# A change to a kernel

A Trainium2 kernel in raw Bass. Each change is traced through the code before it is run; then its result is given, and at the end why.

## The inputs

From the reference program:

~~~python
kernel_name = 'mk_adaln_d1_jaxref_r4_33bfbf'
_drawn_inputs = setup_inputs
def setup_inputs(seed: int=0):
    np.random.seed(seed)
    _w = jnp.asarray
    def _L0_attn_setup():
        import jax, jax.numpy as jnp
        import numpy as np
        EPS = 1.1920929e-07
        def _rms(x):
            return x * jax.lax.rsqrt(jnp.mean(x * x, axis=-1, keepdims=True) + EPS)
        key = jax.random.key(seed)
        k0, k1, k2, k3 = jax.random.split(key, 4)
        B, S, D, DFF = (4, 512, 512, 2048)
        x = jax.random.normal(k0, (B, S, D), dtype=jnp.float32)
        w_qkv = jax.random.normal(k1, (3 * D, D), dtype=jnp.float32) * 0.02
        w_swiglu = jax.random.normal(k2, (2 * DFF, D), dtype=jnp.float32) * 0.02
        w_out = jax.random.normal(k3, (D, DFF), dtype=jnp.float32) * 0.02
        return {'x': x, 'w_qkv': w_qkv, 'w_swiglu': w_swiglu, 'w_out': w_out}
    _L0_attn_in = _L0_attn_setup()
    def _L0_ffn_setup():
        import jax, jax.numpy as jnp
        import numpy as np
        K = 2
        def gelu(v):
            return jax.nn.gelu(v, approximate=False)
        key = jax.random.key(seed)
        ks = jax.random.split(key, 10)
        B, S, D, H, E = (4, 512, 512, 256, 8)
        SH = 2 * H
        u = lambda k_, shape, b: jax.random.uniform(k_, shape, jnp.float32, -b, b)
        return {'x': jax.random.normal(ks[0], (B, S, D), jnp.float32), 'gate_w': u(ks[1], (D, E), 1.0 / D), 'w1': u(ks[2], (E, D, H), 1.0 / D), 'b1': u(ks[3], (E, H), 1.0 / np.sqrt(D)), 'w2': u(ks[4], (E, H, D), 1.0 / H), 'b2': u(ks[5], (E, D), 1.0 / np.sqrt(H)), 'shared_w1': u(ks[6], (D, SH), 1.0 / D), 'shared_b1': u(ks[7], (SH,), 1.0 / np.sqrt(D)), 'shared_w2': u(ks[8], (SH, D), 1.0 / SH), 'shared_b2': u(ks[9], (D,), 1.0 / np.sqrt(SH))}
    _L0_ffn_in = _L0_ffn_setup()
    _L0_c = _w((lambda *s: np.random.randn(*s).astype(np.float32) * 0.05)(2, 512))
    _L0_wmod = _w((lambda *s: np.random.randn(*s).astype(np.float32) * 0.05)(512, 6 * 512) * 512 ** (-0.5))
    _d = {'L0_attn_x': _L0_attn_in['x'], 'L0_attn_w_qkv': _L0_attn_in['w_qkv'], 'L0_attn_w_swiglu': _L0_attn_in['w_swiglu'], 'L0_attn_w_out': _L0_attn_in['w_out'], 'L0_ffn_gate_w': _L0_ffn_in['gate_w'], 'L0_ffn_w1': _L0_ffn_in['w1'], 'L0_ffn_b1': _L0_ffn_in['b1'], 'L0_ffn_w2': _L0_ffn_in['w2'], 'L0_ffn_b2': _L0_ffn_in['b2'], 'L0_ffn_shared_w1': _L0_ffn_in['shared_w1'], 'L0_ffn_shared_b1': _L0_ffn_in['shared_b1'], 'L0_ffn_shared_w2': _L0_ffn_in['shared_w2'], 'L0_ffn_shared_b2': _L0_ffn_in['shared_b2'], 'L0_c': _L0_c, 'L0_wmod': _L0_wmod}
    _x0 = _d['L0_attn_x']
    _d['L0_attn_x'] = jax.random.normal(jax.random.fold_in(jax.random.key(seed), 1), (2, 2048, 512), dtype=_x0.dtype)
    del _x0
    return _d
def setup_inputs(seed=0):
    import zlib
    import numpy as np
    out = dict(_drawn_inputs(seed))
    spreads = {}
    factors = {'L0_attn_w_qkv': 8.0,
     'L0_attn_w_swiglu': 8.0,
     'L0_attn_w_out': 8.0,
     'L0_ffn_gate_w': 170.887,
     'L0_ffn_w1': 200.0,
     'L0_ffn_b1': 200.0,
     'L0_ffn_w2': 187.852,
     'L0_ffn_b2': 200.0,
     'L0_ffn_shared_w1': 200.0,
     'L0_ffn_shared_b1': 200.0,
     'L0_ffn_shared_w2': 200.0,
     'L0_ffn_shared_b2': 200.0}
    for name, (base, spread) in spreads.items():
        noise = np.random.default_rng([zlib.crc32(name.encode()), seed]).standard_normal(out[name].shape)
        drawn = base * np.exp(spread * noise) if base else spread * noise
        out[name] = jnp.asarray(drawn.astype(out[name].dtype))
    for name, factor in factors.items():
        out[name] = (out[name] * factor).astype(out[name].dtype)
    return out
~~~

## The kernel

This version passes the check below. Parts that the changes do not touch are left out, as marked.

~~~python
from collections import namedtuple
from contextlib import ExitStack
import math
import concourse.bass as bass
from concourse import mybir
F32 = mybir.dt.float32
F32R = mybir.dt.float32r
I32 = mybir.dt.int32
U32 = mybir.dt.uint32
ALU = mybir.AluOpType
ACT = mybir.ActivationFunctionType
AX_X = mybir.AxisListType.X
P = 128
TT = 512
LN_EPS = 1e-05
# ... lines 16 to 18 left out
RSQRT_MAGIC = 0x5F3759DF
EXP_LN_SET = "natural_log_exp_and_others"
SILU_SET = "silu_and_others"
GELU_SET = "gelu_and_others"
KB = 1024
# ... lines 24 to 27 left out
def build(nc, x_tok, c, wmod, w_qkv, w_swi, w_sh, w_exp, b1s, b1r, b2p, b2s, gate_w, ident, tri, rank, tokid, ebase,
          thr, jota, steps, dues, jcol_in, list0, zrows, out):
    N, D = x_tok.shape
    NT = N // TT
    NC = D // P
    NB_SEQ = c.shape[1] // NC
    T_SEQ = NT // NB_SEQ
    E = gate_w.shape[1] // NC
    NSUB = TT // P
    NG = N // P
    G_SEQ = NG // NB_SEQ
    H = b1r.shape[1] // E
    HC = H // P
    QKV_W = NC * P
    SWI_W = w_swi.shape[2]
    CHW = NC * TT
    LAST = NT - 1
    NB = w_swi.shape[0] // 2
    NB_S = w_sh.shape[0]
    MOE_W = w_sh.shape[2]
# ... lines 48 to 55 left out
    QKV0, B0, C0, S0, R0 = 0, 4, 12, 20, 24
# ... lines 57 to 67 left out
    with ctx:
        def at(name, kb, shape, dt=F32):
            return nc.alloc_sbuf_tensor_at(name, shape, dt, offset=BASE + int(kb * KB))
        def sem(name):
            return ctx.enter_context(nc.semaphore(name))
        def sems(suffix, names):
            return namedtuple("Sems", names)(*[sem(f"{n}_{suffix}") for n in names.split()])
        w_blk = at("w_blk", 32, [P, NB, 2, SWI_W], F32R)
        w_shr = at("w_shr", 96, [P, NB_S, 2, MOE_W], F32R)
        w_all = at("w_all", 0, [P, E * EXP_W], F32R)
        e_t, W_t, kv_sum, den_t = [[at(f"{n}{i}", 4 * k + 2 * i, [P, D]) for i in range(2)]
                                   for k, n in enumerate(("e_t", "W_t", "kv_sum", "den_t"))]
        rec_t = at("rec_t", 16, [P, D])
        y_t = [at(f"y_t{i}", 18 + 2 * i, [P, D]) for i in range(3)]
        w_t, kv_t = [[at(f"{n}{i}", 24 + 4 * k + 2 * i, [P, D]) for i in range(2)] for k, n in enumerate(("w_t", "kv_t"))]
        c_b = at("c_b", 0, [P, NC * NB_SEQ, P])
        hT = at("hT", 0, [P, CHW])
        hrow = at("hrow", 8, [P, NSUB, D])
        cb1, sbb, gbb, gb_t = [at(n, 24 + 2 * i, [P, D]) for i, n in enumerate(("cb1", "sbb", "gbb", "gb_t"))]
        tab_g = at("tab_g", 16, [P, NSLOT, E])
        tab_h = at("tab_h", 18.25, [P, NSLOT, E])
# ... lines 89 to 94 left out
        raw = [at(f"raw{i}", 128 + 6 * i, [P, SWI_W]) for i in range(2)]
# ... lines 96 to 99 left out
        xr = at("xr", 164, [P, 2 * NSUB, D])
        xc_hi = at("xc_hi", 180, [P, 2, D], F32R)
        xc_lo = at("xc_lo", 184, [P, 2, D], F32R)
# ... lines 103 to 109 stand in the diff
        s_t = at("s_t", 176, [P, 2, TT])
        s_hi = at("s_hi", 180, [P, 3, TT], F32R)
        s_lo = at("s_lo", 186, [P, 3, TT], F32R)
        ga_t = [at(f"ga_t{q}", 192 + 2 * q, [P, D]) for q in range(NB_SEQ)]
# ... lines 114 to 138 left out
        def sm(name, shape, dt=F32):
            n = 4
            for s in shape[1:]:
                n *= s
            t = nc.alloc_sbuf_tensor_at(name, shape, dt, offset=BASE + small[0])
            small[0] += (n + 31) // 32 * 32
            assert small[0] <= SIZE
            return t
# ... lines 147 to 150 left out
        due_t = at("due_t", 198.875, [P, 3, NSLOT], I32)
        mean_w = sm("mean_w", [P, P])
        tri_t = sm("tri_t", [P, P])
        ident_t = sm("ident_t", [P, P])
        tab_at = small[0]
        tab = nc.alloc_sbuf_tensor_at("tab", [P, 2, NSLOT], I32, offset=BASE + tab_at)
        c_t = sm("c_t", [P, NC * NB_SEQ])
        c_e = sm("c_e", [P, NC * NB_SEQ])
# ... lines 159 to 164 stand in the diff
        ms_a = sm("ms_a", [P, 2, 2])
        sd_a = sm("sd_a", [P, 2, 2])
        rk_a = sm("rk_a", [P, 2, 2])
        u_a = sm("u_a", [P, 2])
        a_a = sm("a_a", [P, 2])
        y0_a = sm("y0_a", [P, 2])
        b_a = sm("b_a", [P, 2])
        eps_t = sm("eps_t", [P, 3])
        eps_ln, eps_rms, seed_shift = eps_t[:, 0:1], eps_t[:, 1:2], eps_t[:, 2:3]
        gw_t = sm("gw_t", [P, NC * E])
        rank_t = sm("rank_t", [P, E])
# ... lines 176 to 181 left out
        var_t = sm("var_t", [P, NSUB])
        half_t = sm("half_t", [P, NSUB], I32)
        rstd = sm("rstd", [P, NSUB])
        sqv = sm("sqv", [P, NSUB])
# ... lines 186 to 188 left out
        m1, m2, fst, th = [sm(n, [P, NSUB]) for n in ("m1", "m2", "fst", "th")]
        pos_f = sm("pos_f", [P, NT * NSUB, 2])
        pos = sm("pos", [P, NSUB * 2], U32)
        dues_t = at("dues_t", 27, [P, 3, NSLOT])
        jcol = sm("jcol", [P, 1])
        blk_t = sm("blk_t", [P, 1], U32)
        pay = sm("pay", [P, NSUB, 2, 2])
        lg_rows = at("lg_rows", 196, [E, TT])
        nt_e = sm("nt_e", [P, E])
        cum_e = sm("cum_e", [P, E])
        bank = [ctx.enter_context(nc.psum_tensor(f"bank{i}", [P, TT], F32)) for i in range(8)]
# ... lines 200 to 218 stand in the diff
        n2 = sems("norm_2", "h_ok x1_ok tr_ok hT_ok logit_mm rows_ok lt_mm d_ok th_ok mask_ok rk_mm pos_ok gt_ok gt_tr gr_ok "
                         "cnt_mm tab_ok")
        lst_st = sem("lst_st")
        b_in, tb_in, gs_in = sem("b_in"), sem("tb_in"), sem("gs_in")
        b2_ok, g_st = sem("b2_ok"), sem("g_st")
        gi_in, gin_ok = sem("gi_in"), sem("gin_ok")
        lb_in, lb_tr, lb_ok = sem("lb_in"), sem("lb_tr"), sem("lb_ok")
        rw_in = [sem(f"rw_in{i}") for i in range(NR)]
        NA = 2
        sc_st = [sem(f"sc_st{i}") for i in range(NA)]
        settled, sc_go = sem("settled"), sem("sc_go")
        rt = sems("routed", "tr_ok xh_ok xl_ok up u1_ok u_ok gl_ok gt_ok gh_ok gl_lo dn og_ok gr_ok o_ok")
        PASS = {"b": 0, "c": 1, "s": 2}
        def ch(t, m):
            return t[:, m * TT:(m + 1) * TT]
        def rows(t):
            return t[:, :].rearrange("p (c n) -> p c n", c=NC)
# ... lines 236 to 243 stand in the diff
                return w_swi[j], w_blk[:, p, 0, :], w_blk[:, p, 1, :], SWI_W
            if i < R0:
                j = i - S0
                return w_sh[j], w_shr[:, j, 0, :], w_shr[:, j, 1, :], MOE_W
            e, part = (i - R0) // 2, (i - R0) % 2
            n = H if part == 0 else D
# ... lines 250 to 255 stand in the diff
        block = ctx.enter_context(nc.Block())
# ... lines 257 to 267 stand in the diff
                sp.dma_start(wmod_t[k % 3][:, :], wmod[MOD_ORDER[k]]).then_inc(wmod_in[k % 3], 16)
            def store_mod(k):
                sp.wait_ge(mod_row, k - 1)
                sp.dma_start(mod_dram[MOD_ORDER[k]], wmod_t[k % 3][0:NB_SEQ, 0:D]).then_inc(mod_st, 16)
            def store_y(g):
                sp.wait_ge(a.y_ok, g + 1)
                if g > 0:
                    sp.wait_ge(y_st, 16 * g)
                t, n = g // NSUB, g % NSUB
# ... lines 277 to 289 stand in the diff
            sp.wait_ge(gain_ok, NB_SEQ)
            sp.wait_ge(shift_ok, NB_SEQ)
            for q in range(NB_SEQ):
                sp.dma_start(mod_dram[V_CA, q:q + 1, :], gain_a[q][0:1, :]).then_inc(mod_st, 16)
                sp.dma_start(mod_dram[V_SA, q:q + 1, :], shift_a[q][0:1, :]).then_inc(mod_st, 16)
            sp.wait_ge(mod_mm, 4)
            load_wmod(3)
            load_wmod(4)
            for g in range(NG):
                if g + 2 * NSUB < NG:
                    sp.wait_ge(a.tr_ok, g + 1)
                    sp.wait_ge(xa_in, 16 * (2 + g))
                    sp.dma_start(xr[:, g % (2 * NSUB):g % (2 * NSUB) + 1, :],
                                 rows_of(g + 2 * NSUB)).then_inc(xa_in, 16)
# ... lines 304 to 307 left out
                if g == 3:
                    sp.wait_ge(mod_st, 16 * (2 * NB_SEQ + 2))
# ... lines 310 to 312 left out
                if g == 12:
                    sp.dma_start(list_dram, list0).then_inc(pad_st, 16)
                    sp.dma_start(h_dram[N:N + PADS, :], zrows).then_inc(pad_st, 16)
                    for dst, src in ((gw_t, gate_w), (b1s_t, b1s), (rank_t, rank), (tokid_t, tokid), (ebase_t, ebase)):
                        sp.dma_start(dst[:, :], src).then_inc(const_in, 16)
                if g == NG - 4:
                    sp.wait_ge(mod_st, 16 * (2 * NB_SEQ + 4))
                    sp.wait_ge(y_st, 16 * NSUB)
                    sp.dma_start(x_t[:, :], y_dram[0]).then_inc(x_in, 16)
            def load_r(src, t):
                sp.dma_start(r_t[:, :, :], tokens(src, t)).then_inc(r_in, 16)
# ... lines 324 to 430 left out
            for j in range(1, NSLOT):
                for d in range(1, NA):
                    if j >= d:
                        due = sp.value_load(due_t[0:1, d - 1, j:j + 1], min_val=16, max_val=16 * NSLOT)
                        sp.wait_ge(sc_st[(j - d) % NA], due)
                        sp.sem_inc(settled)
                if j >= NA:
                    sp.wait_ge(sc_st[j % NA], 16 * (j // NA))
                sp.sem_inc(sc_go)
            for s, n in ((y_st, 16 * NG), (pad_st, 32), (mod_st, 16 * (2 * NB_SEQ + 4)), (hT_st, 16 * NT), (x1_st, 16 * NT), (r_st, 16 * NT), (g_st, 16 * NT),
# ... lines 441 to 444 left out
        @block.gpsimd
        def _(pool):
# ... lines 447 to 453 stand in the diff
                if i >= R0:
                    src = src.rearrange("p (m n) -> p m n", n=hi.shape[2])
                nc.gpsimd.tensor_scalar(hi, src, 1.0, 1.0, ALU.mult, ALU.mult).then_inc(w_hi_ok, 1)
                pool.wait_ge(w_hi_ok, i + 1)
                nc.gpsimd.tensor_tensor(lo, src, hi.bitcast(F32), ALU.subtract).then_inc(w_ok, 1)
            def fetch(i):
                pool.wait_ge(w_ok, i - 1)
                src, _, _, n = piece_of(i)
                pool.dma_start(raw[i % 2][:, 0:n] if i < S0 else raw_4[i % 2][:, :], src).then_inc(raw_sw[i % 2], 16)
            pool.wait_ge(w_ok, B0)
            for i in range(B0, B0 + 2):
# ... lines 465 to 469 left out
            pool.wait_ge(a.mm, 3 * NG)
# ... lines 471 to 555 left out
        def _(pe):
# ... lines 557 to 570 left out
            def modulate(dst, k, lhs):
                pe.wait_ge(wmod_in[k % 3], 16 * (k // 3 + 1))
                for m in range(NC):
                    ins = nc.tensor.matmul(dst, lhs(m), wmod_t[k % 3][:, m * D:(m + 1) * D], start=(m == 0),
                                           stop=(m == NC - 1))
                ins.then_inc(mod_mm, 1)
            bank_w, bank_e, bank_kv, bank_h = bank[0:4]
            def turn_group(g):
                pe.wait_ge(a.h_ok, g + 1)
                if g > 0:
                    pe.wait_ge(a.lo_ok, g)
                if 3 <= g < 7:
                    pe.wait_ge(mod_row, g - 2)
                for m in range(NC):
                    ins = nc.tensor.transpose(bank_h[:, m * P:(m + 1) * P], xr[:, g % (2 * NSUB), m * P:(m + 1) * P],
                                              ident_t[:, :])
                ins.then_inc(a.tr_ok, 1)
            def project(g, k):
                i = 3 * g + k
                if k == 0:
                    pe.wait_ge(a.lo_ok, g + 1)
                if i >= 4:
                    g4, k4 = (i - 4) // 3, (i - 4) % 3
                    if k4 == 2:
# ... lines 595 to 605 stand in the diff
                ins.then_inc(a.mm, 1)
            def sums(g):
                pe.wait_ge(a.we_ok, 2 * g + 2)
                if g > 0:
                    pe.wait_ge(a.den_ok, g)
                for m in range(NC):
                    at_ = slice(m * P, (m + 1) * P)
                    ins = nc.tensor.matmul(bank_w[:, at_], w_t[g % 2][:, at_], tri_t[:, :], start=True, stop=True)
                ins.then_inc(a.cum, 1)
# ... lines 615 to 617 left out
                ins.then_inc(a.cum, 1)
                pe.wait_ge(a.kv_ok, g + 1)
                if g > 0:
                    pe.wait_ge(a.sum_ok, g)
                for m in range(NC):
                    at_ = slice(m * P, (m + 1) * P)
                    ins = nc.tensor.matmul(bank_kv[:, at_], kv_t[g % 2][:, at_], tri_t[:, :], start=True, stop=True)
                ins.then_inc(a.cum, 1)
            def same_rows(q):
                return lambda m: c_b[:, m * NB_SEQ + q, :]
# ... lines 628 to 646 stand in the diff
                if 1 <= g < 5:
                    pe.wait_ge(a.lo_ok, g + 2)
                    modulate(bank_h[0:NB_SEQ, :], g + 1, lambda m: c_t[:, m * NB_SEQ:(m + 1) * NB_SEQ])
            def up2(p, t, s):
                f = ffn[p]
                w = w_blk[:, place(s), :, :]
                if t == 0:
                    pe.wait_ge(w_ok, (B0 if p == "b" else C0) + s + 1)
                first = NC * (NT * PASS[p] + t) if s == 0 else None
                for half in range(2):
# ... lines 657 to 660 left out
                    from_x(bank[4 + o % 3][:, :], w, half * QKV_W, first if half == 0 else None).then_inc(f.up, 1)
            def up1(t, s):
                f = ffn["s"]
                if t == 0:
                    pe.wait_ge(w_ok, S0 + s + 1)
                if s >= 2:
                    pe.wait_ge(f.act_ok, NB_S * t + s - 1)
                from_x(bank[4 + s % 2][:, :], w_shr[:, s, :, :], 0, NC * (NT * PASS["s"] + t) if s == 0 else None).then_inc(f.up, 1)
            def down(p, t, s, w, col, nb):
# ... lines 670 to 672 left out
                for g in range(NSUB):
                    if s == 0:
# ... lines 675 to 678 left out
                        elif g == 0:
                            pe.wait_ge(a.den_ok, NG)
# ... lines 681 to 780 left out
            def slot_down(j, at_e):
# ... lines 782 to 786 left out
                for m in range(HC):
                    tok = slice(m * P, (m + 1) * P)
                    hi = w_all[:, bass.ds(at_e + 2 * MOE_W + m * 2 * D, D)]
                    lo = w_all[:, bass.ds(at_e + 2 * MOE_W + m * 2 * D + D, D)]
# ... lines 791 to 841 left out
            for j in range(NSLOT):
# ... lines 843 to 848 left out
                slot_down(j, at_e[j])
                if j + 3 < NSLOT:
# ... lines 851 to 858 stand in the diff
                n_chain[0] += 1
                ins.then_inc(act_chain, 1)
                act.wait_ge(act_chain, n_chain[0])
            def split(ready, count):
# ... lines 863 to 875 stand in the diff
                    act.wait_ge(a.mm, 3 * (g - 1))
                nc.scalar.activation(xc_hi[:, g % 2, :], bank[3][:, :], ACT.Copy).then_inc(a.hi_ok, 1)
            def square_h(g):
                act.wait_ge(a.h_ok, g + 1)
# ... lines 880 to 885 stand in the diff
                act.wait_ge(a.ms_ok, 2 * g + k)
                nc.scalar.activation(junk[1][:, :], bank[4 + i % 4][:, :], ACT.Square,
                                     accum_out=ms_a[:, g % 2, k:k + 1]).then_inc(a.ms_ok, 1)
            def seed(g):
                act.wait_ge(a.ms_ok, 2 * g + 2)
                act.wait_ge(a.r_ok, g // NSUB + 1)
                then(nc.scalar.activation(sd_a[:, g % 2, :], ms_a[:, g % 2, :], ACT.Ln, bias=eps_rms,
                                          scale=r2_a[:, g // NSUB % 2, g % NSUB:g % NSUB + 1]))
                nc.scalar.activation(sd_a[:, g % 2, :], sd_a[:, g % 2, :], ACT.Exp, scale=-0.5).then_inc(a.seed_ok, 1)
            def exponential(g, k, dst):
                i = 3 * g + k
                act.wait_ge(a.rk_ok, g + 1)
                if g >= 2:
                    act.wait_ge(a.cum, 3 * (g - 2) + k + 1)
                    act.wait_ge(a.kv_ok, g - 1)
                nc.scalar.activation(dst[g % 2][:, :], bank[4 + i % 4][:, :], ACT.Exp,
                                     scale=rk_a[:, g % 2, k:k + 1]).then_inc(a.we_ok, 1)
            def sum_kv(g):
                act.wait_ge(a.cum, 3 * (g + 1))
                act.wait_ge(a.sum_ok, g)
                if g >= 2:
                    act.wait_ge(a.y_ok, g - 1)
                if g % G_SEQ == 0:
                    ins = nc.scalar.activation(kv_sum[g % 2][:, :], bank[2][:, :], ACT.Copy)
                else:
                    for m in range(NC):
                        at_ = slice(m * P, (m + 1) * P)
                        ins = nc.scalar.activation(kv_sum[g % 2][:, at_], bank[2][:, at_], ACT.Identity,
                                                   bias=kv_sum[(g - 1) % 2][:, (m + 1) * P - 1:(m + 1) * P])
                ins.then_inc(a.sum_ok, 1)
            def reciprocal(g):
                act.wait_ge(a.den_ok, g + 1)
                act.wait_ge(a.y_ok, g)
                then(nc.scalar.activation(rec_t[:, :], den_t[g % 2][:, :], ACT.Ln, scale=SEED_SCALE))
                nc.scalar.activation(rec_t[:, :], rec_t[:, :], ACT.Exp, scale=-1.0,
                                     bias=seed_shift).then_inc(a.rec_ok, 1)
# ... lines 922 to 944 stand in the diff
                exponential(g, 1, e_t)
                if g >= 1:
                    sum_kv(g - 1)
                    reciprocal(g - 1)
                if 1 <= g < 5:
                    take_row(g + 1)
                if g == NG - 2:
                    split(x_in, 16)
            def block_bc(p, t, s):
                f = ffn[p]
                act.wait_ge(f.up, 2 * (NB * t + s) + 1)
                nc.scalar.activation(act_t[:, s % 2, :], bank[4 + 2 * s % 3][:, :], ACT.Silu).then_inc(f.act_ok, 1)
                act.wait_ge(f.s_ok, NB * t + s + 1)
                nc.scalar.activation(s_hi[:, s % 3, :], s_t[:, s % 2, :], ACT.Copy).then_inc(f.sh_ok, 1)
            def block_s(t, s):
# ... lines 960 to 963 left out
                nc.scalar.activation(s_t[:, s % 2, :], bank[4 + s % 2][:, :], ACT.Gelu,
                                     bias=b1s_t[:, s:s + 1]).then_inc(f.act_ok, 1)
# ... lines 966 to 968 left out
                nc.scalar.activation(s_hi[:, (NB_S * t + s) % 3, :], s_t[:, s % 2, :], ACT.Copy).then_inc(f.sh_ok, 1)
            def take_hT(u, g):
                act.wait_ge(n2.tr_ok, NSUB * u + g + 1)
# ... lines 972 to 974 left out
                nc.scalar.activation(rows(hT)[:, :, g * P:(g + 1) * P],
                                     norm_bank(u)[:, :].rearrange("p (m n) -> p m n", m=NC), ACT.Copy).then_inc(n2.hT_ok, 1)
            def take_logits(u):
                act.wait_ge(n2.logit_mm, u + 1)
                nc.scalar.activation(lg_rows[:, :], norm_bank(u)[0:E, :], ACT.Copy).then_inc(n2.rows_ok, 1)
# ... lines 980 to 1058 left out
            def slot_o(j):
# ... lines 1060 to 1062 left out
                nc.scalar.activation(p_t[j % 2][:, :], bank_o[j % 2][:, :], ACT.Copy,
                                     scale=gate_t[:, j:j + 1]).then_inc(rt.og_ok, 1)
# ... lines 1065 to 1080 left out
        def _(dve):
# ... lines 1082 to 1086 left out
            def then(ins):
                n_chain[0] += 1
                ins.then_inc(dve_chain, 1)
                dve.wait_ge(dve_chain, n_chain[0])
            dve.wait_ge(c_exp, 1)
            then(nc.vector.tensor_scalar(c_e[:, :], c_e[:, :], 1.0, None, ALU.add))
            then(nc.vector.reciprocal(c_e[:, :], c_e[:, :]))
            nc.vector.tensor_tensor(c_t[:, :], c_t[:, :], c_e[:, :], ALU.mult).then_inc(c_silu, 1)
# ... lines 1095 to 1146 stand in the diff
            def columns_lo(g):
                dve.wait_ge(a.hi_ok, g + 1)
                nc.vector.tensor_tensor(xc_lo[:, g % 2, :], bank[3][:, :], xc_hi[:, g % 2, :].bitcast(F32),
                                        ALU.subtract).then_inc(a.lo_ok, 1)
            def scales(g):
                t, n = g // NSUB, g % NSUB
                dve.wait_ge(a.r_ok, t + 1)
                dve.wait_ge(a.ms_ok, 2 * g + 2)
                then(nc.vector.tensor_scalar(u_a[:, :], ms_a[:, g % 2, :], r2_a[:, t % 2, n:n + 1], RMS_EPS, ALU.mult,
                                             ALU.add))
                dve.wait_ge(a.seed_ok, g + 1)
                sd = sd_a[:, g % 2, :]
                then(nc.vector.tensor_tensor(a_a[:, :], sd, sd, ALU.mult))
                then(nc.vector.tensor_tensor(y0_a[:, :], sd, r_pair[:, t % 2, n, :], ALU.mult))
                then(nc.vector.scalar_tensor_tensor(out=b_a[:, :], in0=a_a[:, :], scalar=-0.5, in1=u_a[:, :], op0=ALU.mult,
                                                    op1=ALU.mult))
                nc.vector.scalar_tensor_tensor(out=rk_a[:, g % 2, :], in0=b_a[:, :], scalar=1.5, in1=y0_a[:, :],
                                               op0=ALU.add, op1=ALU.mult).then_inc(a.rk_ok, 1)
            def k_times_v(g):
                t, n = g // NSUB, g % NSUB
                dve.wait_ge(a.mm, 3 * g + 3)
                dve.wait_ge(a.we_ok, 2 * g + 1)
                if g >= 2:
                    dve.wait_ge(a.cum, 3 * (g - 1))
                nc.vector.scalar_tensor_tensor(out=kv_t[g % 2][:, :], in0=bank[4 + (3 * g + 2) % 4][:, :],
                                               scalar=r_pair[:, t % 2, n, 0:1], in1=w_t[g % 2][:, :], op0=ALU.mult,
                                               op1=ALU.mult).then_inc(a.kv_ok, 1)
            def in_chunks(t):
                return t[:, :].rearrange("p (c n) -> p c n", c=NC)
            def denominator(g):
                dve.wait_ge(a.cum, 3 * g + 1)
                dve.wait_ge(a.den_ok, g)
                if g % G_SEQ == 0:
                    then(nc.vector.tensor_scalar(W_t[g % 2][:, :], bank[0][:, :], W_EPS, None, ALU.add))
                else:
                    sum_before = in_chunks(W_t[(g - 1) % 2])[:, :, P - 1:P].broadcast_to([P, NC, P])
                    then(nc.vector.tensor_tensor(in_chunks(W_t[g % 2]), in_chunks(bank[0]), sum_before, ALU.add))
                dve.wait_ge(a.cum, 3 * g + 2)
                nc.vector.scalar_tensor_tensor(out=den_t[g % 2][:, :], in0=bank[1][:, :], scalar=1.0, in1=W_t[g % 2][:, :],
                                               op0=ALU.add, op1=ALU.mult).then_inc(a.den_ok, 1)
            def quotient(g):
                dve.wait_ge(a.rec_ok, g + 1)
                dve.wait_ge(a.sum_ok, g + 1)
                if g >= 3:
                    dve.wait_ge(y_st, 16 * (g - 2))
                y = y_t[g % 3][:, :]
                n_chain[0] += 1
                nc.vector.tensor_tensor(den_t[g % 2][:, :], den_t[g % 2][:, :], rec_t[:, :], ALU.mult).then_inc(dve_chain, 1)
# ... lines 1195 to 1230 stand in the diff
                        if t + 1 < NT:
                            for m in range(2):
                                ins = statistics(NSUB * (t + 1) + m)
                            then(ins)
                        roots(t)
# ... lines 1236 to 1243 stand in the diff
                f = ffn[p]
                dve.wait_ge(f.up, 2 * (NB * t + s) + 2)
                dve.wait_ge(f.act_ok, NB * t + s + 1)
                nc.vector.tensor_tensor(s_t[:, s % 2, :], act_t[:, s % 2, :], bank[4 + (2 * s + 1) % 3][:, :],
                                        ALU.mult).then_inc(f.s_ok, 1)
                dve.wait_ge(f.sh_ok, NB * t + s + 1)
                nc.vector.tensor_tensor(s_lo[:, s % 3, :], s_t[:, s % 2, :], s_hi[:, s % 3, :].bitcast(F32),
                                        ALU.subtract).then_inc(f.sl_ok, 1)
# ... lines 1252 to 1566 left out
def kernel(**inputs):
# ... lines 1568 to 1571 left out
    B, S, D = x.shape
    nc_, n = D // P, B * S
    E, _, H = inputs["L0_ffn_w1"].shape
# ... lines 1575 to 1578 left out
    w_qkv = np.asarray(inputs["L0_attn_w_qkv"]).T
    w_qkv = np.concatenate([w_qkv[:, D:2 * D], w_qkv[:, 0:D], w_qkv[:, 2 * D:]], axis=1).reshape(nc_, P, 3 * D)
# ... lines 1581 to 1594 left out
    first = [32 * KB // 4 + e * 4096 for e in range(4)] + [0, 4096] + [96 * KB // 4, 112 * KB // 4]
# ... lines 1596 to 1631 left out
~~~

## The check

Each version is built for the chip and then run in the instruction-level simulator with its race detector on. The run must end, and the outputs must be finite and agree with the reference within bounds. A version can fail by a data race, a semaphore race, a deadlock, NaN or inf, wrong values, a read of memory that it has not written, or a refusal by the build. The simulator fills memory that was never written with NaN and refuses most reads of bytes that still belong to an earlier tile.

## Change 1, to the kernel above

~~~diff
--- before.py
+++ after.py
@@ -103,7 +103,7 @@
         gain_a = [at(f"gain_a{q}", 188 + 4 * q, [P, D]) for q in range(NB_SEQ)]
         shift_a = [at(f"shift_a{q}", 190 + 4 * q, [P, D]) for q in range(NB_SEQ)]
         junk = [at(f"junk{i}", 200 + 2 * i, [P, D]) for i in range(2)]
-        raw_q = [raw[0], raw[1]] + [at(f"raw_q{i}", 92 + 6 * i, [P, SWI_W]) for i in range(2)]
+        raw_q = at("raw_q", 92, [P, NC, SWI_W])
         wmod_t = [at(f"wmod_t{i}", k, [P, CHW]) for i, k in enumerate((148, 156, 140))]
         r_t = at("r_t", 164, [P, NSUB, D])
         act_t = at("act_t", 172, [P, 2, TT])
@@ -159,6 +159,8 @@
         stat_a = sm("stat_a", [P, 2, NSUB, 6])
         mv_a = sm("mv_a", [P, 2, NSUB, 2])
         rs_a = sm("rs_a", [P, 2, NSUB])
+        va_a = sm("va_a", [P, 2, NSUB])
+        sv_a = sm("sv_a", [P, 2, NSUB])
         ss_a = sm("ss_a", [P, 2, NSUB])
         r_pair = sm("r_pair", [P, 2, NSUB, 2])
         r2_a = sm("r2_a", [P, 2, NSUB])
@@ -200,19 +202,21 @@
         b_qk, b_x = bank[6], bank[7]
         const_in, c_in, turn_in = sem("const_in"), sem("c_in"), sem("turn_in")
         wmod_in = [sem(f"wmod_in{v}") for v in range(3)]
-        raw_in = [sem(f"raw_in{i}") for i in range(4)]
+        raw_in = [sem(f"raw_in{i}") for i in range(2)]
+        part_in = [sem(f"part_in{k}") for k in range(3)]
+        part_hi, part_ok = sem("part_hi"), sem("part_ok")
         raw_sw = [sem("raw_sw0"), sem("raw_sw1")]
         w_hi_ok, w_ok = sem("w_hi_ok"), sem("w_ok")
         set_ok = sem("set_ok")
         c_exp, c_silu = sem("c_exp"), sem("c_silu")
         mod_mm, mod_row, gain_ok, shift_ok = [sem(n) for n in ("mod_mm", "mod_row", "gain_ok", "shift_ok")]
         mod_st = sem("mod_st")
-        xa_in, x_in, r_in = sem("xa_in"), sem("x_in"), sem("r_in")
+        x0_in, xa_in, x_in, r_in = sem("x0_in"), sem("xa_in"), sem("x_in"), sem("r_in")
         r_st, x1_st, out_st = sem("r_st"), sem("x1_st"), sem("out_st")
         xh_ok, xl_ok = sem("xh_ok"), sem("xl_ok")
         y_st, hT_st, pad_st = sem("y_st"), sem("hT_st"), sem("pad_st")
         hr_st = sem("hr_st")
-        a = sems("first", "h_ok sq_ok r_ok tr_ok hi_ok lo_ok mm ms_ok seed_ok rk_ok we_ok kv_ok cum den_ok sum_ok rec_ok y_ok")
+        a = sems("first", "h_ok va_ok sv_ok sq_ok ss_ok r_ok tr_ok hi_ok lo_ok mm ms_ok seed_ok rk_ok we_ok kv_ok cum den_ok sum_ok rec_ok y_ok")
         act_chain, pool_chain, dve_chain = sem("act_chain"), sem("pool_chain"), sem("dve_chain")
         ffn = {p: sems(p, "up act_ok s_ok sh_ok sl_ok dn ev_ok") for p in "bcs"}
         bc_in, r0_ok = sem("bc_in"), sem("r0_ok")
@@ -236,8 +240,6 @@
         def tokens(dram, t):
             return dram[t * TT:(t + 1) * TT, :].rearrange("(g p) d -> p g d", p=P)
         def piece_of(i):
-            if i < B0:
-                return w_qkv[i], w_blk[:, 1 + i, 0, :], w_blk[:, 1 + i, 1, :], SWI_W
             if i < S0:
                 j = i - B0
                 p = place(j % NB)
@@ -250,6 +252,10 @@
             at_ = E_PLACE[e] * KB // 4 + part * 2 * MOE_W
             both = w_all[:, at_:at_ + 2 * MOE_W].rearrange("p (m k n) -> p m k n", k=2, n=n)
             return w_exp[e, part], both[:, :, 0, :], both[:, :, 1, :], MOE_W
+        def part_of(h):
+            k, two = h // 2, slice(h % 2 * 2, h % 2 * 2 + 2)
+            cols = slice(k * D, (k + 1) * D)
+            return raw_q[:, two, cols], w_blk[:, 1 + two.start:1 + two.stop, 0, cols], w_blk[:, 1 + two.start:1 + two.stop, 1, cols]
         SP_PIECES = 8
         def norm_bank(u):
             return b_x if u < LAST else bank[6]
@@ -257,11 +263,12 @@
         @block.sync
         def _(sp):
             def piece(i):
-                if i >= B0:
-                    sp.wait_ge(w_ok, max(i - 1, B0))
+                sp.wait_ge(w_ok, max(i - 1, B0))
                 src, _, _, n = piece_of(i)
-                place_ = raw_q[i] if i < B0 else raw[i % 2]
-                sp.dma_start(place_[:, 0:n], src).then_inc(raw_in[i if i < B0 else i % 2], 16)
+                sp.dma_start(raw[i % 2][:, 0:n], src).then_inc(raw_in[i % 2], 16)
+            def load_part(k):
+                sp.dma_start(raw_q[:, :, k * D:(k + 1) * D],
+                             w_qkv.rearrange("m p n -> p m n")[:, :, k * D:(k + 1) * D]).then_inc(part_in[k], 16)
             def rows_of(g, n=1):
                 return x_tok[g * P:(g + n) * P, :].rearrange("(g p) d -> p g d", p=P)
             def load_wmod(k):
@@ -277,13 +284,15 @@
                 dst = y_dram[t].rearrange("p (c n) -> p c n", c=NC)[:, :, n * P:(n + 1) * P]
                 sp.dma_start(dst, y_t[g % 3][:, :].rearrange("p (c n) -> p c n", c=NC)).then_inc(y_st, 16)
             sp.dma_start(c_t[:, :], c).then_inc(c_in, 16)
-            sp.dma_start(xr[:, 0:NSUB, :], rows_of(0, NSUB)).then_inc(xa_in, 16)
             load_wmod(0)
             load_wmod(1)
+            sp.dma_start(xr[:, 0:1, :], rows_of(0)).then_inc(x0_in, 16)
             for dst, src in ((ident_t, ident), (tri_t, tri)):
                 sp.dma_start(dst[:, :], src).then_inc(turn_in, 16)
-            for i in range(B0):
-                piece(i)
+            load_part(0)
+            sp.dma_start(xr[:, 1:NSUB, :], rows_of(1, NSUB - 1)).then_inc(xa_in, 16)
+            load_part(1)
+            load_part(2)
             load_wmod(2)
             sp.wait_ge(xa_in, 16)
             sp.dma_start(xr[:, NSUB:2 * NSUB, :], rows_of(NSUB, NSUB)).then_inc(xa_in, 16)
@@ -447,7 +456,7 @@
             def split_piece(i):
                 _, hi, lo, n = piece_of(i)
                 if i < SP_PIECES:
-                    pool.wait_ge(raw_in[i % 2], 16 * (i // 2))
+                    pool.wait_ge(raw_in[i % 2], 16 * (i // 2 - 1))
                 else:
                     pool.wait_ge(raw_sw[i % 2], 16 * ((i - SP_PIECES) // 2 + 1))
                 src = raw[i % 2][:, 0:n] if i < S0 else raw_4[i % 2][:, :]
@@ -595,11 +604,9 @@
                         pe.wait_ge(a.kv_ok, g4 + 1)
                     else:
                         pe.wait_ge(a.we_ok, 2 * g4 + k4 + 1)
-                if i == 3:
-                    pe.wait_ge(shift_ok, NB_SEQ)
                 for m in range(NC):
-                    if i == 0:
-                        pe.wait_ge(w_ok, m + 1)
+                    if g == 0 and m % 2 == 0:
+                        pe.wait_ge(part_ok, 2 * k + m // 2 + 1)
                     tok = slice(m * P, (m + 1) * P)
                     ins = by_tokens(bank[4 + i % 4][:, :], xc_hi[:, g % 2, tok], xc_lo[:, g % 2, tok],
                                     w_blk[:, 1 + m, :, :], k * D, m == 0, m == NC - 1)
@@ -628,19 +635,24 @@
             pe.wait_ge(c_silu, 2)
             modulate(bank[0][:, :], 0, same_rows(0))
             modulate(bank[1][:, :], 1, same_rows(0))
-            modulate(bank[2][:, :], 0, same_rows(1))
             pe.wait_ge(turn_in, 32)
             turn_group(0)
-            modulate(bank[7][:, :], 1, same_rows(1))
             for g in range(NG):
                 project(g, 0)
+                if g == 1:
+                    pe.wait_ge(gain_ok, 1)
+                    modulate(bank[0][:, :], 1, same_rows(1))
                 if 0 < g and g + 1 < NG:
                     turn_group(g + 1)
                 project(g, 1)
                 if g == 0:
+                    modulate(bank[2][:, :], 0, same_rows(1))
+                    project(g, 2)
                     turn_group(1)
+                    continue
                 if g == 1:
                     pe.wait_ge(gain_ok, NB_SEQ)
+                    pe.wait_ge(shift_ok, NB_SEQ)
                 if g >= 1:
                     sums(g - 1)
                 project(g, 2)
@@ -851,8 +863,8 @@
                     at_e.append(expert(j + 3))
         @block.scalar
         def _(act):
+            nc.scalar.preload_act_table_set(EXP_LN_SET)
             act.wait_ge(c_in, 16)
-            nc.scalar.preload_act_table_set(EXP_LN_SET)
             nc.scalar.activation(c_e[:, :], c_t[:, :], ACT.Exp, scale=-1.0).then_inc(c_exp, 1)
             n_chain = [0]
             def then(ins):
@@ -863,13 +875,16 @@
                 act.wait_ge(ready, count)
                 for m in range(NC):
                     nc.scalar.activation(ch(x_hi, m), ch(x_t, m), ACT.Copy).then_inc(xh_ok, 1)
-            def weights_hi(i):
-                act.wait_ge(raw_in[i], 16)
-                _, hi, _, n = piece_of(i)
-                nc.scalar.activation(hi, raw_q[i][:, 0:n], ACT.Copy).then_inc(w_hi_ok, 1)
+            def weights_hi(h):
+                raw_, hi, _ = part_of(h)
+                act.wait_ge(part_in[h // 2], 16)
+                ins = nc.scalar.activation(hi, raw_, ACT.Copy).then_inc(part_hi, 1)
+                if h == 5:
+                    act.wait_ge(part_hi, 6)
+                    act.sem_inc(w_hi_ok, B0)
             def take_shift(q):
                 act.wait_ge(mod_mm, 2 * (q + 1))
-                nc.scalar.activation(shift_a[q][:, :], bank[1 if q == 0 else 7][:, :], ACT.Copy).then_inc(shift_ok, 1)
+                nc.scalar.activation(shift_a[q][:, :], bank[1 if q == 0 else 0][:, :], ACT.Copy).then_inc(shift_ok, 1)
             def columns_hi(g):
                 act.wait_ge(a.tr_ok, g + 1)
                 if g >= 2:
@@ -880,6 +895,15 @@
                 act.wait_ge(a.sq_ok, g)
                 nc.scalar.activation(junk[0][:, :], xr[:, g % (2 * NSUB), :], ACT.Square,
                                      accum_out=ss_a[:, g // NSUB % 2, g % NSUB:g % NSUB + 1]).then_inc(a.sq_ok, 1)
+            def seed_spread(t, first=0, end=NSUB):
+                act.wait_ge(a.va_ok, t + 1 if (t, first) == (0, 0) else t + 2)
+                then(nc.scalar.activation(sv_a[:, 0, first:end], va_a[:, t % 2, first:end], ACT.Ln))
+                nc.scalar.activation(sv_a[:, 0, first:end], sv_a[:, 0, first:end], ACT.Exp, scale=-0.5).then_inc(a.sv_ok, 1)
+            def seed_root(t):
+                act.wait_ge(a.sq_ok, NSUB * (t + 1))
+                act.wait_ge(a.r_ok, t)
+                then(nc.scalar.activation(sv_a[:, 1, :], ss_a[:, t % 2, :], ACT.Ln, bias=eps_rms, scale=1.0 / D))
+                nc.scalar.activation(sv_a[:, 1, :], sv_a[:, 1, :], ACT.Exp, scale=-0.5).then_inc(a.ss_ok, 1)
             def square(g, k):
                 i = 3 * g + k
                 act.wait_ge(a.mm, i + 1)
@@ -922,23 +946,35 @@
             def take_row(k):
                 act.wait_ge(mod_mm, k + 3)
                 nc.scalar.activation(wmod_t[k % 3][0:NB_SEQ, 0:D], bank[3][0:NB_SEQ, :], ACT.Copy).then_inc(mod_row, 1)
+            seed_spread(0, 0, 1)
             weights_hi(0)
-            take_shift(0)
             weights_hi(1)
             columns_hi(0)
+            take_shift(0)
             weights_hi(2)
             weights_hi(3)
-            take_shift(1)
-            for g in range(NSUB):
-                square_h(g)
+            seed_spread(0, 1, NSUB)
+            weights_hi(4)
+            weights_hi(5)
+            square_h(0)
             for g in range(NG):
                 square(g, 0)
                 if g + 1 < NG:
                     columns_hi(g + 1)
+                if g == 0:
+                    for n in range(1, NSUB):
+                        square_h(n)
+                    seed_root(0)
+                if g == 2:
+                    take_shift(1)
                 t, n = g // NSUB + 1, g % NSUB
+                if t < NT and n == 0:
+                    seed_spread(t)
                 if t < NT and n in (1, 2):
                     square_h(NSUB * t + 2 * n - 2)
                     square_h(NSUB * t + 2 * n - 1)
+                    if n == 2:
+                        seed_root(t)
                 square(g, 1)
                 seed(g)
                 exponential(g, 0, w_t)
@@ -1095,52 +1131,65 @@
             dve.wait_ge(c_silu, 1)
             nc.vector.tensor_copy(c_b[:, :, :], c_t[:, :].rearrange("p (k o) -> p k o", o=1).broadcast_to(
                 [P, NC * NB_SEQ, P])).then_inc(c_silu, 1)
-            def rsqrt(dst, var, half, tmp_):
-                then(nc.vector.tensor_scalar(half, var.bitcast(I32), 1, None, ALU.logical_shift_right))
-                then(nc.vector.tensor_scalar(dst.bitcast(I32), half, -1.0, float(RSQRT_MAGIC), ALU.mult, ALU.add))
-                for _ in range(3):
-                    then(nc.vector.tensor_tensor(tmp_, dst, dst, ALU.mult))
-                    then(nc.vector.scalar_tensor_tensor(out=tmp_, in0=tmp_, scalar=-0.5, in1=var, op0=ALU.mult,
-                                                        op1=ALU.mult))
-                    then(nc.vector.scalar_tensor_tensor(out=dst, in0=tmp_, scalar=1.5, in1=dst, op0=ALU.add,
-                                                        op1=ALU.mult))
             def split(g):
                 for m in range(NC):
                     dve.wait_ge(xh_ok, g + m + 1)
                     nc.vector.tensor_tensor(ch(x_lo, m), ch(x_t, m), ch(x_hi, m).bitcast(F32),
                                             ALU.subtract).then_inc(xl_ok, 1)
-            def weights_lo(i):
-                dve.wait_ge(w_hi_ok, i + 1)
-                _, hi, lo, n = piece_of(i)
-                nc.vector.tensor_tensor(lo, raw_q[i][:, 0:n], hi.bitcast(F32), ALU.subtract).then_inc(w_ok, 1)
+            def weights_lo(h):
+                raw_, hi, lo = part_of(h)
+                dve.wait_ge(part_hi, h + 1)
+                nc.vector.tensor_tensor(lo, raw_, hi.bitcast(F32), ALU.subtract).then_inc(part_ok, 1)
+                if h == 5:
+                    dve.wait_ge(part_ok, 6)
+                    dve.sem_inc(w_ok, B0)
             def take_gain(q):
                 dve.wait_ge(mod_mm, 1 + 2 * q)
                 nc.vector.tensor_scalar(gain_a[q][:, :], bank[2 * q][:, :], 1.0, None, ALU.add).then_inc(gain_ok, 1)
             def statistics(g):
-                dve.wait_ge(xa_in, 16 * (1 if g < NSUB else 2 if g < 2 * NSUB else g - 2 * NSUB + 3))
+                if g == 0:
+                    dve.wait_ge(x0_in, 16)
+                else:
+                    dve.wait_ge(xa_in, 16 * (1 if g < NSUB else 2 if g < 2 * NSUB else g - 2 * NSUB + 3))
                 return nc.vector.bn_stats(stat_a[:, g // NSUB % 2, g % NSUB, :], xr[:, g % (2 * NSUB), :])
-            def deviations(t):
-                for n in range(NSUB):
+            def deviations(t, first=0, end=NSUB):
+                for n in range(first, end):
                     ins = nc.vector.bn_aggr(mv_a[:, t % 2, n, :], stat_a[:, t % 2, n, :])
                 then(ins)
-                then(nc.vector.tensor_scalar(var_t[:, :], mv_a[:, t % 2, :, 1], LN_EPS, None, ALU.add))
-                rsqrt(rs_a[:, t % 2, :], var_t[:, :], half_t[:, :], sqv[:, :])
+                nc.vector.tensor_scalar(va_a[:, t % 2, first:end], mv_a[:, t % 2, first:end, 1], LN_EPS, None,
+                                        ALU.add).then_inc(a.va_ok, 1)
+            def one_step(dst, seed_, of):
+                step = sqv[:, 0:dst.shape[1]]
+                then(nc.vector.tensor_tensor(step, seed_, seed_, ALU.mult))
+                then(nc.vector.scalar_tensor_tensor(out=step, in0=step, scalar=-0.5, in1=of, op0=ALU.mult, op1=ALU.mult))
+                then(nc.vector.scalar_tensor_tensor(out=dst, in0=step, scalar=1.5, in1=seed_, op0=ALU.add, op1=ALU.mult))
+            def spread(t, first=0, end=NSUB):
+                dve.wait_ge(a.sv_ok, t + 1 if (t, first) == (0, 0) else t + 2)
+                dve.wait_ge(a.va_ok, t + 1 if (t, first) == (0, 0) else t + 2)
+                one_step(rs_a[:, t % 2, first:end], sv_a[:, 0, first:end], va_a[:, t % 2, first:end])
             def norm(g):
                 t, n = g // NSUB, g % NSUB
                 q = t // T_SEQ
                 row = xr[:, g % (2 * NSUB), :]
                 dve.wait_ge(gain_ok, q + 1)
-                dve.wait_ge(shift_ok, q + 1)
                 then(nc.vector.scalar_tensor_tensor(out=row, in0=row, scalar=mv_a[:, t % 2, n, 0:1], in1=gain_a[q][:, :],
                                                     op0=ALU.subtract, op1=ALU.mult))
-                nc.vector.scalar_tensor_tensor(out=row, in0=row, scalar=rs_a[:, t % 2, n:n + 1], in1=shift_a[q][:, :],
+                if g > 0:
+                    dve.wait_ge(shift_ok, q + 1)
+                    shift(g)
+            def shift(g):
+                t, n = g // NSUB, g % NSUB
+                row = xr[:, g % (2 * NSUB), :]
+                by = shift_a[t // T_SEQ] if g > 0 else bank[1]
+                nc.vector.scalar_tensor_tensor(out=row, in0=row, scalar=rs_a[:, t % 2, n:n + 1], in1=by[:, :],
                                                op0=ALU.mult, op1=ALU.add).then_inc(a.h_ok, 1)
             def roots(t):
                 dve.wait_ge(a.sq_ok, NSUB * (t + 1))
                 pair = r_pair[:, t % 2, :, :]
                 then(nc.vector.tensor_scalar(var_t[:, :], ss_a[:, t % 2, :], 1.0 / D, RMS_EPS, ALU.mult, ALU.add))
-                rsqrt(rstd[:, :], var_t[:, :], half_t[:, :], sqv[:, :])
-                then(nc.vector.tensor_copy(pair[:, :, 0], rstd[:, :]))
+                dve.wait_ge(a.ss_ok, t + 1)
+                one_step(rstd[:, :], sv_a[:, 1, :], var_t[:, :])
+                nc.vector.tensor_copy(pair[:, :, 0], rstd[:, :])
                 then(nc.vector.tensor_scalar(pair[:, :, 1], rstd[:, :], -1.0, None, ALU.mult))
                 nc.vector.scalar_tensor_tensor(out=r2_a[:, t % 2, :], in0=rstd[:, :], scalar=1.0 / D, in1=rstd[:, :],
                                                op0=ALU.mult, op1=ALU.mult).then_inc(a.r_ok, 1)
@@ -1195,36 +1244,52 @@
                 then(nc.vector.tensor_tensor(y, kv_sum[g % 2][:, :], rec_t[:, :], ALU.mult))
                 nc.vector.scalar_tensor_tensor(out=y, in0=den_t[g % 2][:, :], scalar=2.0, in1=y, op0=ALU.subtract,
                                                op1=ALU.mult, reverse0=True).then_inc(a.y_ok, 1)
-            for g in range(NSUB):
-                ins = statistics(g)
-            then(ins)
-            deviations(0)
-            weights_lo(0)
+            then(statistics(0))
+            deviations(0, 0, 1)
+            spread(0, 0, 1)
             take_gain(0)
             norm(0)
+            weights_lo(0)
+            dve.wait_ge(mod_mm, 2)
+            shift(0)
             weights_lo(1)
             columns_lo(0)
             weights_lo(2)
             weights_lo(3)
             for g in range(1, NSUB):
-                norm(g)
+                ins = statistics(g)
+            then(ins)
+            deviations(0, 1, NSUB)
+            weights_lo(4)
+            weights_lo(5)
+            spread(0, 1, NSUB)
+            norm(1)
+            columns_lo(1)
+            norm(2)
+            norm(3)
             roots(0)
+            scales(0)
+            for m in range(NSUB):
+                ins = statistics(NSUB + m)
+            then(ins)
+            deviations(1)
             take_gain(1)
-            for g in range(NG):
+            for g in range(1, NG):
                 t, n = g // NSUB + 1, g % NSUB
-                if g >= 1:
-                    k_times_v(g - 1)
+                k_times_v(g - 1)
                 if g >= 2:
                     quotient(g - 2)
                 if g == NG - 1:
                     split(0)
                 if t < NT:
                     if n == 0:
-                        for m in range(0 if g == 0 else 2, NSUB):
+                        for m in range(2, NSUB):
                             ins = statistics(NSUB * t + m)
                         then(ins)
                         deviations(t)
                     elif n < 3:
+                        if n == 1:
+                            spread(t)
                         norm(NSUB * t + 2 * n - 2)
                         norm(NSUB * t + 2 * n - 1)
                     else:
@@ -1236,8 +1301,7 @@
                 if g + 1 < NG:
                     columns_lo(g + 1)
                 scales(g)
-                if g >= 1:
-                    denominator(g - 1)
+                denominator(g - 1)
             k_times_v(NG - 1)
             quotient(NG - 2)
             def block_bc(p, t, s):
~~~

### Trace

1. Hunks in order.
 - `raw_q` becomes one tile at 92 KB.
 - `va_a`, `sv_a` are added.
 - Semaphores: `raw_in` shrinks to 2; `part_in`, `part_hi`, `part_ok`, `x0_in`, `va_ok`, `sv_ok`, `ss_ok` are new.
 - `piece_of` loses `i < B0`; `part_of(h)` appears.
 - SP: `load_part`, row 0 loaded alone on `x0_in`.
 - Pool: `16 * (i // 2 - 1)`.
 - PE: waits on `part_ok`; the second sequence's modulations move into the loop, the shift's from bank 7 to bank 0; g = 0 is reordered with `continue`.
 - ACT: table preload first, `weights_hi` by six parts, `seed_spread`, `seed_root`, new order.
 - DVE: `rsqrt` replaced by `one_step`, `norm`/`shift` split, new prologue, loop from g = 1.

2. Space of `raw_q`. With SWI_W = 1536 it takes 4 × 6 KB, 92 to 116. `w_blk` starts at 32 with 12 KB per place, so places 1 to 4 (the QKV weights) end at 92. The load therefore touches only places 5 and 6. Could Pool write those places early? It waits `pool.wait_ge(w_ok, B0)`, and DVE raises `w_ok` by 4 only after `part_ok` reaches 6, when every read of `raw_q` is complete. Closed.

3. Counts of the pieces. `raw_in[0]` now gets its first 16 from piece 4, and `16 * (4 // 2 - 1)` = 16; pieces 6 and 7 wait 32. `w_hi_ok`: for i = 4 Pool waits 5, which needs both ACT's 4 and Pool's own 1, so no subset meets it. `w_ok` >= 4 can be met only by DVE's increment, since Pool adds to it later. Closed.

4. Weight parts. h = 0..5 gives k = 0,0,1,1,2,2 and halves of two chunks. `project(0, k)` waits 2k+1 at m = 0 and 2k+2 at m = 2, the last being 6. `weights_lo` issues h in that order. Source and destination slices are both [128, 2, 512]. Agrees.

5. Bank 1 is read by DVE in `shift(0)` and by ACT in `take_shift(0)`. The Trainium skill's PSUM page counts two engines reading one bank and quadrant together as a collision. Can they overlap? ACT reaches `take_shift(0)` after `columns_hi(0)`, which waits `tr_ok` 1; `turn_group(0)` waits `h_ok` 1, and `shift(0)` raises `h_ok` on completion. Ordered. `shift(0)` has one PSUM tensor input, which is legal.

6. Bank 0 takes the second sequence's shift after `pe.wait_ge(gain_ok, 1)`, so `take_gain(0)` has read it. `mod_mm` runs 1, 2, 3 (bank 2), 4 (bank 0), matching `take_gain(1)` at 3 and `take_shift(1)` at 4. `sums(0)` follows waits for `gain_ok` 2 and `shift_ok` 2. Closed.

7. Reload of `xr` slot 0 while ACT may still square it? SP first waits `gain_ok` 2; `take_gain(1)` comes after `roots(0)`, which waits `sq_ok` 4. Closed. Row 0 is guarded by `x0_in` 16, rows 1 to 3 by `xa_in` 16.

8. The counters of the new seeds. `va_ok`: `deviations(0, 0, 1)` gives 1, `deviations(0, 1, NSUB)` gives 2, `deviations(1)` gives 3. `seed_spread(0, 0, 1)` waits 1, `seed_spread(0, 1, NSUB)` waits 2, `seed_spread(1)` waits t + 2 = 3. The numbers match the intended producers; the order on the queues remains to be walked.

9. First part of the walk. DVE: statistics(0), `va_ok` 1, waits `sv_ok` 1 (ACT's first seed), `take_gain(0)`, norm, `weights_lo(0)`, shift(0), `weights_lo(1)`, `columns_lo(0)`, parts 2 and 3, `va_ok` 2, parts 4 and 5. ACT: seed, parts 0 and 1, `columns_hi(0)`, `take_shift(0)`, parts 2 and 3, seed on `va_ok` 2, parts 4 and 5, `square_h(0)`. Each wait has its producer ahead. PE runs projects 0, 1, the modulation, project 2, then `turn_group(1)` on `h_ok` 2 from `norm(1)`. All clear so far.

10. ACT, loop g = 0: `square(0, 0)` waits `mm` 1 and makes `ms_ok` 1. `columns_hi(1)` on `tr_ok` 2 gives `hi_ok` 2, so DVE passes `columns_lo(1)`, then norms 2 and 3 give `h_ok` 4. ACT does `square_h(1..3)`, `sq_ok` 4, and `seed_root(0)`, `ss_ok` 1. DVE's `roots(0)` completes with `r_ok` 1.

11. What does each do next? ACT has t = 0 // 4 + 1 = 1 and n = 0, so `if t < NT and n == 0: seed_spread(t)` runs, waiting `a.va_ok` >= 3. `square(g, 1)` comes after it in the body. DVE's next call is `scales(0)`, with `dve.wait_ge(a.ms_ok, 2 * g + 2)` = 2. Its `deviations(1)`, the third `va_ok` increment, stands below: `scales(0)`, four `statistics`, `then(ins)`, `deviations(1)`.

12. Could anything else break the circle? `ms_ok` is raised only in `square`: `square(0, 0)` made 1, and the second is `square(0, 1)`, behind `seed_spread(1)` on ACT's queue. `va_ok` is raised only in `deviations`: 2 so far, the third behind `scales(0)`. ACT waits for DVE's 3 and DVE waits for ACT's 2. A queue does not pass a wait that stands ahead. The cycle does not depend on timing.

13. Is the same cycle in later trips? At g = 4, DVE's body runs `deviations(2)` (`va_ok` 4) before `scales(4)`, while ACT's `seed_spread(2)` waits 4. Those would be in a workable order; only the g = 0 prologue, with `scales(0)` above `deviations(1)`, is inverted.

14. Remaining places. `sv_a[:, 0]` is rewritten only after the next `deviations`, which follows the previous `spread` on DVE. `seed_root(t)` waits `r_ok` t before rewriting `sv_a[:, 1]`. Whether omitted DVE lines still call the removed `rsqrt` cannot be seen; it carries no weight.

15. Forecast: the certain fault met first is the stall at g = 0, ACT in `seed_spread(1)` on `va_ok` 3 and DVE in `scales(0)` on `ms_ok` 2. PE and SP then starve behind them. No printed access races before that point, so the run should end as a deadlock.

Verdict before the run: it deadlocks (chance of passing: 3 in 100).

### Result

The version deadlocked.

~~~text
DeadlockException: Deadlock detected!
simulate(): machine quiescent with 38 timeline(s) still parked — deadlock:
  core 0 I-1660: parked on SemWait { wait: SyncWait { sync_type: semaphore, id: 106, ant_name: Some("raw_in0"), wait_mode: sem_ge_imm, wait_value: Some(16), wait_reg: None }, receive_overhead_ns: 35 }
  core 0 I-17095: parked on SemWait { wait: SyncWait { sync_type: semaphore, id: 139, ant_name: Some("va_ok_first"), wait_mode: sem_ge_imm, wait_value: Some(3), wait_reg: None }, receive_overhead_ns: 8 }
  core 0 I-20265: parked on SemWait { wait: SyncWait { sync_type: semaphore, id: 148, ant_name: Some("ms_ok_first"), wait_mode: sem_ge_imm, wait_value: Some(2), wait_reg: None }, receive_overhead_ns: 7 }
[cut]
~~~

## Trying a fix

Step 12 has it: `va_ok_first` 3 is ACT's wait, `ms_ok_first` 2 DVE's; `raw_in0` 16 starves behind them. One cure is to let `scales(0)` follow `deviations(1)`. The same slip recurs: PE awaits `shift_ok` 2 at g == 1, while ACT's `take_shift(1)` stands at g == 2 behind `mm` 7, from `project(2, 0)`.

~~~diff
--- before.py
+++ after.py
@@ -966,5 +966,5 @@
                         square_h(n)
                     seed_root(0)
-                if g == 2:
+                if g == 1:
                     take_shift(1)
                 t, n = g // NSUB + 1, g % NSUB
@@ -1269,9 +1269,9 @@
             norm(3)
             roots(0)
-            scales(0)
             for m in range(NSUB):
                 ins = statistics(NSUB + m)
             then(ins)
             deviations(1)
+            scales(0)
             take_gain(1)
             for g in range(1, NG):
~~~

`deviations(1)` needs only `xa_in` 32, so `va_ok` reaches 3 and ACT proceeds to `square(0, 1)`. At g == 1, PE raises `mod_mm` to 4 before `turn_group(2)`, so `take_shift(1)` can run before PE needs `shift_ok` 2. Bank 0 stays protected until `sums(0)`, and `spread(0, 1, NSUB)` has read `sv_a` before it is rewritten. The remaining risk is a third circle or race in later groups or left-out lines; the counts walked through g = 4 agree. Chance of passing: 85 in 100.

The patched version failed with a data race.

~~~text
RaceCondition: Single-core race (core 0)
WRITE(e_t0_52) without proper synchronization with prior op READ(c_b_68) which is PE instruction #69, but this WRITE is only synchronized with PE instructions through #56.
Prior Instruction I-2823 :  PE Matmult wait:S[wmod_in1]>=16 out=[dt.float32@bank0_set:[[512, 128], [1, 512]]] in=[dt.float32@wmod_t1_101_set:[[2048, 128], [1, 512]], dt.float32@c_b_68_set+128:[[1024, 128], [1, 128]]] start_tensor_calc=True stop_tensor_calc=False tile_size=(128, 128) tile_position=(0, 0) 
Current Instruction I-17109 : ACT Activation wait:S[rk_ok_first]>=1 out=[dt.float32@e_t0_52_set:[[512, 128], [1, 512]]] in=[dt.float32@bank5_set:[[512, 128], [1, 512]], 0, dt.float32@rk_a_172_set+1:[[4, 128], [1, 1]], 0] func=ActivationFunctionType.Exp  update:S[we_ok_first]++1
~~~

### A second try, on top of the first

The first patch passed the prologue circle: ACT now reaches `exponential(0, 1, e_t)`, and a race that the stall hid shows. `c_b` takes NC * NB_SEQ * P * 4 = 4 KB from offset 0, and `e_t0` is the 2 KB at the same offset. PE's fourth modulation, into `bank[0]` with `wmod_t1`, reads `c_b` in every `m`. The change moved it to g == 1, after `project(1, 0)`, while ACT writes `e_t0` at g == 0 behind `rk_ok` 1 only. `mm` 2, met through `square(0, 1)`, covers PE work before that modulation. The repair tried here holds the first write of `e_t` until `mod_mm` is 4. A wait before that call keeps the new order on PE and leaves `w_t`, outside `c_b`, free to be written earlier.

~~~diff
--- before.py
+++ after.py
@@ -979,4 +979,6 @@
                 seed(g)
                 exponential(g, 0, w_t)
+                if g == 0:
+                    act.wait_ge(mod_mm, 4)
                 exponential(g, 1, e_t)
                 if g >= 1:
~~~

The fourth `mod_mm` increment follows all reads of `c_b`, so the overwrite is ordered. No new circle should arise: `project(1, 0)` is i = 3, which needs `lo_ok` 2 and no `we_ok`, and the modulation needs `gain_ok` 1; both precede this ACT wait. The fifth increment lies behind `lo_ok` 3, hence behind a later `columns_hi(2)`. `e_t1` is written later on ACT. A second alias in left-out lines remains possible. Chance of passing: 86 in 100.

The patched version passed the check.

The run confirms that the patched version ends with right values and no race in the simulator; it was not run on a chip. The patch cures all three faults. The code calls for the `take_shift(1)` move, but no run tested it alone. The second try credits `mm` 2 with too much: it covers PE only through `project(0, 1)`. The third modulation, `project(0, 2)` and `turn_group(1)` are covered by `tr_ok` 2, which ACT waits for in `columns_hi(1)`. Neither wait covers `project(1, 0)` or the fourth modulation. The `mod_mm` wait gives up the overlap of `exponential(0, 1, e_t)`, and of ACT's work after it, with PE's fourth modulation; the change's new orders on PE stay.

## Why change 1 failed

The rule comes from the code: a queue waits at its first unmet `wait_ge`, so nothing behind that wait can supply the count.

- **First circle:** before the change ACT took no seed from `va_ok`, so `square(0, 1)` waited for nothing that DVE raised after `scales(0)`.
- **Second circle:** `take_shift(1)` stood in ACT's prologue, and PE met the wait for `shift_ok` 2 inside `project(1, 0)`, ahead of its matmuls. The change moved it to trip 2. There `square(2, 0)` needs PE past its wait in trip 1, and so does `sum_kv(0)` of ACT's trip 1, through `cum` 3.
- **Alias:** bytes that another engine reads may be overwritten only after a wait that covers its last read of them. Before the change all four modulations from `c_b` stood ahead of `project(0, 0)` on PE, so the `mm` waits that ACT passed before writing `e_t` covered them. Once the fourth modulation stood in trip 1, no wait that ACT passed before its first write of `e_t` covered it.

A chip would hang in either circle too: its engines synchronise only through semaphores.

The trace in hindsight. The stall is the one traced. Steps 10 to 12 decided it. The message shows the wanted values 3 and 2; the counts reached, 2 and 1, come from the code.

Step 6 states the waits of `sums(0)` rightly but is wrong to end with "Closed." The second `shift_ok` came from ACT's trip 2, behind `cum` 3 and `mm` 7, both of which need PE past that wait. It also left `c_b` against `e_t` untested, which is the race that the first try met. Step 15's "No printed access races before that point" concerns only what comes before the stall; this race lay after it. The patched version has none of these faults.

Step 2 is true of the places of `w_blk`, but it does not mention that 92 to 116 KB also covers `w_shr` from 96 KB. In the printed code those pieces go through Pool's `split_piece` as well, so the wait on `w_ok` that it cites likely covers them too; the order of Pool's calls is partly left out.

Step 14 left open whether left-out lines still call `rsqrt`. The version was built and ran until it deadlocked, so no such call stopped the build.

To carry over. When a wait is added, or work is moved between a prologue and a software-pipelined loop, walk each queue's first trips and check that the increments each wait needs do not stand, directly or through other queues, behind that same wait. For each read that moves later, check which tile aliases its bytes by then.
